# A change to a kernel

A Trainium2 kernel in raw Bass. Each change is traced through the code before it is run; then its result is given, and at the end why.

## The inputs

From the reference program:

~~~python
kernel_name = 'mk_adaln_attn_ffn_d2_seqx_r4_9a46e1'
~~~

The reference program's inputs, by name, type and shape:

~~~text
x: float32 [8, 512, 256]
cond_512: float32 [8, 128]
itok_BxS_0_999: int32 [8, 512]
itok_BxS_0_4: int32 [8, 512]
cond_64: float32 [8, 64]
fside_Bx32_0: float32 [8, 32]
mask_BxS_ik0: int32 [8, 512]
L0_cond_k_aff_w: float32 [256, 128]
L0_cond_k_aff_b: float32 [256]
L0_cond_k_w: float32 [256, 256]
L0_cond_k_b: float32 [256]
L0_cond_o_aff_w: float32 [256, 128]
L0_cond_o_aff_b: float32 [256]
L0_cond_o_w: float32 [256, 256]
L0_cond_o_b: float32 [256]
L0_attn_w_qkv: float32 [768, 256]
L0_attn_b_qkv: float32 [768]
L0_attn_w1_write: float32 [64, 256]
L0_attn_w2_write: float32 [64, 256]
L0_attn_w1_read: float32 [64, 256]
L0_attn_w2_read: float32 [64, 256]
L0_attn_w_out: float32 [256, 256]
L0_attn_b_out: float32 [256]
L0_attn_decay_logits: float32 [16]
L0_attn_bias_scale: float32 [16]
L0_cond2_pw_g: float32 [250, 256]
L0_cond2_pw_b: float32 [250, 256]
L0_cond2_cp_g: float32 [5, 256]
L0_cond2_cp_b: float32 [5, 256]
L0_cond2_tm_g: float32 [5, 256]
L0_cond2_tm_b: float32 [5, 256]
L0_cond2_ms_g: float32 [3, 256]
L0_cond2_ms_b: float32 [3, 256]
L0_cond2_mem_W1: float32 [128, 256]
L0_cond2_mem_b1: float32 [256]
L0_cond2_mem_W2: float32 [256, 256]
L0_cond2_mem_b2: float32 [256]
L0_cond2_mem_g: float32 [256]
L0_cond2_mem_be: float32 [256]
L0_cond2_noi_W1: float32 [64, 256]
L0_cond2_noi_b1: float32 [256]
L0_cond2_noi_W2: float32 [256, 256]
L0_cond2_noi_b2: float32 [256]
L0_cond2_noi_g: float32 [256]
L0_cond2_noi_be: float32 [256]
L0_cond2_res_W1: float32 [32, 256]
L0_cond2_res_b1: float32 [256]
L0_cond2_res_W2: float32 [256, 256]
L0_cond2_res_b2: float32 [256]
L0_cond2_res_g: float32 [256]
L0_cond2_res_be: float32 [256]
L0_cond2_int_W1: float32 [1536, 256]
L0_cond2_int_b1: float32 [256]
L0_cond2_int_W2: float32 [256, 256]
L0_cond2_int_b2: float32 [256]
L0_cond2_int_g: float32 [256]
L0_cond2_int_be: float32 [256]
L0_cond2_aw: float32 [6]
L0_ffn_Wr: float32 [256, 8]
L0_ffn_br: float32 [8]
L0_ffn_W1: float32 [8, 256, 1024]
L0_ffn_b1: float32 [8, 1024]
L0_ffn_W2: float32 [8, 1024, 256]
L0_ffn_b2: float32 [8, 256]
L1_cond_down_project: float32 [256, 64]
L1_cond_down_gamma: float32 [128, 64]
L1_cond_down_beta: float32 [128, 64]
L1_cond_up_project: float32 [64, 256]
L1_cond_up_gamma: float32 [128, 256]
L1_cond_up_beta: float32 [128, 256]
L1_attn_Wq: float32 [256, 256]
L1_attn_bq: float32 [256]
L1_attn_Wk: float32 [256, 256]
L1_attn_bk: float32 [256]
L1_attn_Wv: float32 [256, 256]
L1_attn_bv: float32 [256]
L1_attn_Wo: float32 [256, 256]
L1_attn_bo: float32 [256]
L1_attn_orf: float32 [64, 16]
L1_cond2_W_dec: float32 [128, 7710]
L1_cond2_b_dec: float32 [7710]
L1_cond2_V: float32 [30, 256]
L1_ffn_weight_q: int8 [256, 256]
L1_ffn_weight_scale: float32 [256]
L1_ffn_bias: float32 [256]
~~~

## The kernel

This version passes the check below. Parts that the changes do not touch are left out, as marked.

~~~python
from contextlib import ExitStack
import numpy as np
import concourse.bass as bass
from concourse import mybir
F32 = mybir.dt.float32
BF16 = mybir.dt.bfloat16
I32 = mybir.dt.int32
I8 = mybir.dt.int8
U32 = mybir.dt.uint32
ALU = mybir.AluOpType
ACT = mybir.ActivationFunctionType
X = mybir.AxisListType.X
P = 128
B, S, D = 8, 512, 256
T = S // P
K2 = D // P
H, DH = 16, 16
HG = 4
E, CAP, HID = 8, 80, 1024
SLOTS = E * CAP
ROWS = B * CAP
ST = ROWS // P
KH = HID // P
M = 64
LN_EPS = 1e-5
MASKED = 1.0e30
LARGE = 3.0e38
ROUND = 12582912.0
NOFF = 6
KR = 30
# ... lines 31 to 33 left out
AT = {"var1": -5, "z": -4, "h1": -3, "h1b": 0, "var2": 1, "kx": 0, "h2": 3,
      "x": -5, "kxmm": -4, "t": 1, "h": 8, "s": 12, "u": 15, "y": 21, "f": 27, "pos": 36, "disp": 46,
      "pair": 3, "full": 18, "turn1": 55}
def offsets(fields):
    out, at = {}, 0
    for name, n in fields:
        out[name] = (at, at + n)
        at += n
    return out, at
def spread(ap, at, n, step=0):
    dims = [list(d) for d in ap.ap]
    dims.insert(at, [step, n])
    return bass.AP(ap.tensor, ap.offset, dims)
def program(nc, a, out, scratch_kind="Internal", parts="ABC"):
    R0, n0 = offsets(ROWS0)
    R1, n1 = offsets(ROWS1)
    x1_d = nc.dram_tensor("x1_d", [B, P, T, D], F32, kind=scratch_kind).ap()
    gate_d = nc.dram_tensor("gate_d", [B, P, 4 * T], F32, kind=scratch_kind).ap()
    buf_d = nc.dram_tensor("buf_d", [E, P, K2, B, CAP], F32, kind=scratch_kind).ap()
    y_d = nc.dram_tensor("y_d", [E * ROWS, D], F32, kind=scratch_kind).ap()
    prow_d = nc.dram_tensor("prow_d", [B, 2 * D + 2 * M + 2 * D], F32, kind=scratch_kind).ap()
    wdec_d = nc.dram_tensor("wdec_d", [B, P, K2, D], F32, kind=scratch_kind).ap()
    PR = {"demk": (0, D), "dg": (D, D + M), "db": (D + M, D + 2 * M), "ug": (D + 2 * M, 2 * D + 2 * M),
          "ub": (2 * D + 2 * M, 3 * D + 2 * M), "bias": (3 * D + 2 * M, 4 * D + 2 * M)}
    top = ExitStack()
    with top:
        def sb_in(ctx, name, shape, dt=F32):
            return ctx.enter_context(nc.sbuf_tensor(name, shape, dt))
        bank = [top.enter_context(nc.psum_tensor(f"bank{i}", [P, 512], F32)) for i in range(8)]
        ident = sb_in(top, "ident", [P, P])
        pcol = sb_in(top, "pcol", [P, B, 8])
        eps_ln = sb_in(top, "eps_ln", [P, 2])
        class Sems:
            def __init__(self, ctx, prefix):
                self.ctx, self.prefix, self.by = ctx, prefix, {}
            def __call__(self, name):
                if name not in self.by:
                    self.by[name] = self.ctx.enter_context(nc.semaphore(f"{self.prefix}_{name}"))
                return self.by[name]
            def clear(self):
                nums = [s.num for s in self.by.values()]
                nc.all_engine_barrier(sems_to_clear=range(min(nums), max(nums) + 1))
        def chain_of(eng, sem):
            n = [0]
            def done(ins):
                n[0] += 1
                ins.then_inc(sem, 1)
                return n[0]
            def settle():
                eng.wait_ge(sem, n[0])
            return done, settle
        if True:
            l0 = ExitStack()
            with l0:
                sb = lambda name, shape, dt=F32: sb_in(l0, name, shape, dt)
                kow = sb("kow", [P, 2, K2, D])
                wqk = sb("wqk", [P, K2, 2 * D])
                wvl = sb("wvl", [P, K2, 2 * D])
                wout = sb("wout", [P, K2, D])
# ... lines 93 to 110 left out
                with st:
# ... lines 112 to 147 left out
                    NG = 4
# ... lines 149 to 152 left out
                    UT_BANK = (0, 1, 2, 7)
                    sctx = ExitStack()
                    with sctx:
                        s = Sems(sctx, "s0")
                        with nc.Block() as block:
                            @block.sync
                            def _(sp):
                                for dst, name in ((cond, "cond"), (affw, "affw"), (affb, "affb"), (kow, "kow"),
                                                  (dlr, "dlr"), (cst, "cst"), (ident, "ident")):
                                    sp.dma_start(dst[:], a[name]).then_inc(s("load1"), 16)
                                sp.dma_start(rows[:], spread(a["rows0"], 0, P)).then_inc(s("load1"), 16)
                                for dst, name in ((posd, "posd"), (low, "low"), (w1all, "w1all"), (m1, "m1"), (m2, "m2"),
                                                  (ib1, "ib1"), (wqk, "wqk")):
                                    sp.dma_start(dst[:], a[name]).then_inc(s("load2"), 16)
                                sp.dma_start(mrow[:], spread(a["mrow"], 0, B)).then_inc(s("load2"), 16)
# ... lines 168 to 191 left out
                            def _(pool):
                                pool.memset(ones[:], 1.0).then_inc(s("ones_ok"), 1)
                                pool.memset(eps_ln[:, 0:1], LN_EPS).then_inc(s("ones_ok"), 1)
                                pool.memset(eps_ln[:, 1:2], 1e-8).then_inc(s("ones_ok"), 1)
                            @block.tensor
                            def _(pe):
                                pe.wait_ge(s("load1"), 128)
                                for w in range(2):
                                    for m in range(K2):
                                        mm = pe.matmul(bank[0][:, (w * K2 + m) * B:(w * K2 + m + 1) * B], affw[:, w, m, :],
                                                       cond[:, 0, :], start=True, stop=True)
                                mm.then_inc(s("style_mm"), 1)
                                pe.wait_ge(s("sq_ok"), 2)
# ... lines 205 to 214 left out
                                for j, k in enumerate((P, 64, 32)):
                                    mm = pe.matmul(bank[3 + j][0:B, 0:D], cond[0:k, j, :], m1[0:k, j, :], start=True, stop=True)
                                    mm.then_inc(s("m1_mm"), 1)
                                pe.wait_ge(s("load3"), 80)
                                for m in range(K2):
                                    for k in range(KR):
                                        mm = pe.matmul(bank[6 + m][:, k * B:(k + 1) * B], wdc[:, k, m * P:(m + 1) * P],
                                                       cond[:, 0, :], start=True, stop=True)
                                mm = pe.matmul(bank[7][0:KR, D:D + B], wdc[:, :, D], cond[:, 0, :], start=True, stop=True)
                                mm.then_inc(s("u_mm"), 1)
                                pe.wait_ge(s("g1_ok"), 1)
                                pe.wait_ge(s("u_ok"), 1)
                                for j in range(3):
                                    for m in range(K2):
                                        mm = pe.transpose(bank[6][:, (j * K2 + m) * B:(j * K2 + m + 1) * B],
                                                          g1[:, j, m * P:(m + 1) * P], ident[0:B, 0:B])
                                mm.then_inc(s("g1t_mm"), 1)
                                pe.wait_ge(s("dem_sq"), 1)
                                for g in range(NG):
                                    for n in range(4 * g, 4 * g + 4):
                                        mm = pe.transpose(bank[UT_BANK[g]][0:KR, (n % 4) * P:(n % 4 + 1) * P], uu[:, n % K2, n // K2, :], ident[:, :])
                                    mm.then_inc(s("ut_mm"), 1)
                                pe.wait_ge(s("g1t_ok"), 1)
# ... lines 238 to 242 left out
                                pe.wait_ge(s("ut_ok"), NG)
                                pe.matmul(bank[7][0:B, 0:D], ul[:, :], vv[:, :], start=True, stop=True).then_inc(s("brow_mm"), 1)
                                for n in range(B * K2):
                                    if n >= 3:
                                        pe.wait_ge(s("wde_ok"), n - 2)
                                    pe.matmul(bank[n % 3][:, 0:D], ut[:, n // 4, (n % 4) * P:(n % 4 + 1) * P], vv[:, :], start=True, stop=True)\
                                        .then_inc(s("wde_mm"), 1)
                                pe.wait_ge(s("g2_ok"), 1)
                                for j in range(3):
                                    for m in range(K2):
                                        mm = pe.transpose(bank[6][:, (j * K2 + m) * B:(j * K2 + m + 1) * B],
                                                          g2[:, j, m * P:(m + 1) * P], ident[0:B, 0:B])
                                mm.then_inc(s("g2t_mm"), 1)
                                pe.wait_ge(s("g2t_ok"), 1)
# ... lines 257 to 265 left out
                                for n in range(2):
                                    mm = pe.matmul(bank[3 + n][0:B, 0:hw], cond[:, 0, :], dgu[:, n * hw:(n + 1) * hw],
                                                   start=True, stop=True)
                                mm.then_inc(s("dgu_mm"), 1)
                            @block.scalar
# ... lines 271 to 302 left out
                            def _(dve):
# ... lines 304 to 342 left out
                                done(dve.tensor_tensor(wint[:, 0:K2, :], wint[:, 0:K2, :], w1all[:, 8:10, :], ALU.add))
                                done(dve.tensor_scalar(wqk[:, :, 0:D], wqk[:, :, 0:D], -0.25, None, ALU.mult))
                                b0 = R0["bs"][0]
                                done(dve.tensor_scalar(rows[:, b0:b0 + H], rows[:, b0:b0 + H], -1.0, None, ALU.mult))
# ... lines 347 to 426 left out
                NPR = 4
# ... lines 428 to 431 left out
                NKB = 4 * (T - 1) + T + 1
                kk = sb("kk", [P, HG, NKB * P])
                def blocks(g, at, n):
                    ap = kk[:, g, at * P:(at + 1) * P]
                    return ap if n == 1 else bass.AP(ap.tensor, ap.offset, [list(ap.ap[0]), [(T + 1) * P, n], list(ap.ap[-1])])
                tiles_of = lambda src, n: src[:, 0:P] if n == 1 else src[:, 0:n * P].rearrange("p (n k) -> p n k", k=P)
                KEYS = ((0, 4, 4), (1, 4, 3), (4, 3, 0), (8, 2, 1), (12, 1, 2))
# ... lines 439 to 468 left out
                N = len(units)
                long_before = [sum(i == T - 1 for _, i in units[0:u]) for u in range(N)]
                QK_BANK = (4, 5, 0, 1)
                PARTS = ((0, 5), (5, 9))
                SIDE = (6, 7)
                def iteration(b1, b2, b3):
                    lctx = ExitStack()
                    with lctx:
                        s = Sems(lctx, "a")
                        def started(*streams):
                            return [[g, next(g)] for g in streams]
                        def advance(streams, slot):
                            for pair in streams:
                                while pair[1] is not None and pair[1] <= slot:
                                    pair[1] = next(pair[0], None)
                        def interleave(unit, streams):
                            for u in range(0, N, 2):
                                if b2 is not None:
                                    unit(u)
                                advance(streams, u)
                                advance(streams, u + 1)
                            assert all(due is None for _, due in streams)
                        with nc.Block() as block:
# ... lines 492 to 518 left out
                                def gather(src, dst, k):
                                    for t in range(T):
                                        if k:
                                            pool.wait_ge(s(f"gath{t}"), 16 * k)
                                        pool.indirect_dma_start(
                                            out=dst[:, t, :], out_offset=None, in_=src,
                                            in_offset=bass.IndirectOffsetOnAxis(ap=ids[:, k * T + t:k * T + t + 1].bitcast(U32), axis=0))\
                                            .then_inc(s(f"gath{t}"), 16)
# ... lines 527 to 587 left out
                            def _(pe):
                                def token_stream():
# ... lines 590 to 604 left out
                                    for m in range(K2):
                                        for t in range(T):
                                            mm = pe.transpose(bank[SIDE[m]][:, t * P:(t + 1) * P], nA1[:, t, m * P:(m + 1) * P], ident[:])
                                        mm.then_inc(s("aT_mm"), 1)
                                    yield AT["turn1"] + 2
# ... lines 610 to 615 left out
                                def router_stream():
                                    srcs = ((x1, None, "x"), (gb[:, :, 2 * D:3 * D], "tt_ok", "t"), (nB, "h_ok", "h"),
                                            (gac[:, :, 0:D], "ss_ok", "s"))
                                    for n, (src, ready, at) in enumerate(srcs):
# ... lines 620 to 625 left out
                                        for m in range(K2):
                                            for t in range(T):
                                                mm = pe.transpose(bank[SIDE[m]][:, t * P:(t + 1) * P], src[:, t, m * P:(m + 1) * P], ident[:])
                                            mm.then_inc(s("cat_mm"), 1)
                                    yield AT["u"]
# ... lines 631 to 649 left out
                                    for m in range(K2):
                                        for t in range(T):
                                            mm = pe.transpose(bank[SIDE[m]][:, t * P:(t + 1) * P], nB[:, t, m * P:(m + 1) * P], ident[:])
                                        mm.then_inc(s("fT_mm"), 1)
                                    yield AT["f"] + 2
# ... lines 655 to 665 left out
                                                           start=(j == 0), stop=(j == t))
                                    mm.then_inc(s("pos_mm"), 1)
                                    w = SLOTS // 2
                                    for m in range(K2):
                                        for c in range(2):
                                            yield AT["disp"] + 3 * m + c
                                            pe.wait_ge(s("disp_ok"), T)
                                            if m:
                                                pe.wait_ge(s("bf_ok"), c + 1)
                                            for t in range(T):
                                                mm = pe.matmul(bank[SIDE[c]][:, 0:w], nB[:, t, m * P:(m + 1) * P],
                                                               disp[:, t, c * w:(c + 1) * w], start=(t == 0), stop=(t == T - 1))
                                            mm.then_inc(s("bf_mm"), 1)
                                now = lambda m, t: cT[:, m, 1 + t * P:1 + (t + 1) * P]
                                before = lambda m, t: cT[:, m, t * P:(t + 1) * P]
                                def project_lines():
                                    pe.wait_ge(s("c0_ok"), 1)
                                    for t in range(T):
                                        for lo, hi, at in ((0, 448, now), (448, 512, before)):
                                            for m in range(K2):
                                                mm = pe.matmul(bank[t][:, lo:hi], at(m, t), wvl[:, m, lo:hi],
                                                               start=(m == 0), stop=(m == K2 - 1))
                                        mm.then_inc(s("vl_mm"), 1)
                                def project():
                                    for t in range(T):
                                        if t >= 2:
                                            pe.wait_ge(s("vl_ok"), t - 1)
                                        for m in range(K2):
                                            mm = pe.matmul(bank[QK_BANK[t]][:], now(m, t), wqk[:, m, :], start=(m == 0), stop=(m == K2 - 1))
                                        mm.then_inc(s("qk_mm"), 1)
                                def turn_features():
                                    pe.wait_ge(s("vl_ok"), T)
                                    pe.wait_ge(s("qk_ok"), 1)
                                    pe.wait_ge(s("pad_ok"), 1)
                                    for g in range(HG):
                                        for side in range(2):
                                            n = 2 * g + side
                                            if g >= 2:
                                                pe.wait_ge(s(f"qkT_ok{g % 2}"), side + 1)
                                            for t in range(T):
                                                src = qk[:, t, side, HG * g:HG * g + HG, :].rearrange("p h r -> p (h r)")
                                                mm = pe.transpose(bank[n % 4][:, t * P:(t + 1) * P], src, ident[:])
                                            mm.then_inc(s("qkT_mm"), 1)
                                    pe.wait_ge(s("qkT_ok0"), 4)
                                    pe.wait_ge(s("qkT_ok1"), 4)
                                    pe.wait_ge(s("v_ok"), 1)
                                    pe.wait_ge(s("gap_ok"), 1)
                                def row_of(u):
                                    return units[u][0] // HG, 32 * (units[u][0] % HG)
                                def incidence(u):
                                    i = units[u][1]
                                    g, r = row_of(u)
                                    k = long_before[u]
                                    if k >= 2:
                                        pe.wait_ge(s("inc_used"), k - 1)
                                    if k % 2:
                                        pe.wait_ge(s("inc_mm"), k)
                                    if u == N // 2 + 4 * T:
                                        pe.wait_ge(s("att_ok"), 1)
                                    pe.matmul(bank[2][:, (k % 2) * P:(k % 2 + 1) * P], qT[r:r + 32, g, i * P:(i + 1) * P],
                                              kk[r:r + 32, g, (NKB - 1) * P:NKB * P], start=True, stop=True)\
                                        .then_inc(s("inc_mm"), 1)
                                def logits(u):
                                    i = units[u][1]
                                    g, r = row_of(u)
                                    n = min(i + 2, T) * P
                                    pe.matmul(bank[u % 2][:, 0:n], qT[r:r + 32, g, i * P:(i + 1) * P],
                                              kk[r:r + 32, g, T * i * P:T * i * P + n], start=True, stop=False)
                                def mask(u):
                                    i = units[u][1]
                                    pe.matmul(bank[u % 2][:, i * P:(i + 1) * P], identb[:], negb[:], start=False, stop=True)\
                                        .then_inc(s("score_mm"), 1)
                                def scores(u):
                                    if u >= 2:
                                        pe.wait_ge(s("max_ok"), u)
                                    if units[u][1] == T - 1:
                                        incidence(u)
                                    logits(u)
                                    logits(u + 1)
                                    if units[u][1] == T - 1:
                                        incidence(u + 1)
                                    mask(u)
                                    mask(u + 1)
                                def turn(u):
                                    h, i = units[u]
                                    pe.wait_ge(s("exp_ok"), u + 1)
                                    if u >= 2:
                                        pe.wait_ge(s("prT_ok"), u - 1)
                                    for j in range(i + 1):
                                        mm = pe.transpose(bank[3 + u % 2][:, j * P:(j + 1) * P], pr[:, u % NPR, j * P:(j + 1) * P], ident[:])
                                    mm.then_inc(s("turn_mm"), 1)
                                def values(u):
                                    i = units[u][1]
                                    pe.wait_ge(s("prT_ok"), u + 2)
                                    if u == N // 2:
                                        pe.wait_ge(s("raw_ok"), 1)
                                    for j in range(i + 1):
                                        for x in range(2):
                                            p, c = units[u + x][0] // 2, units[u + x][0] % 2
                                            r = 32 * (p % HG)
                                            mm = pe.matmul(bank[5][r:r + 32, i * P:(i + 1) * P], vp[:, j, p, DH * c:DH * c + 2 * DH],
                                                           prT[:, (u + x) % 3, j * P:(j + 1) * P], start=(c == 0 and j == 0), stop=(c == 1 and j == i))
                                    mm.then_inc(s("val_mm"), 1)
                                def turn_sums(c):
                                    pe.wait_ge(s("rinv_ok"), c + 1)
                                    pe.wait_ge(s("inc_used"), H // 2 + 4 if c == 0 else H)
                                    for t in range(T):
                                        mm = pe.transpose(bank[2][0:H // 2, t * P:(t + 1) * P], rinv[:, t, 8 * c:8 * c + 8], ident[:])
                                    mm.then_inc(s("rT_mm"), 1)
                                def broadcast_sums(c):
                                    pe.wait_ge(s("rT_ok"), c + 1)
                                    pe.matmul(bank[2][:], sel[:], rT, start=True, stop=True).then_inc(s("rb_mm"), 1)
                                def unit(u):
                                    if u + 2 < N:
                                        scores(u + 2)
                                    turn(u)
                                    turn(u + 1)
                                    if u:
                                        values(u - 2)
                                    if u == N // 2 + 4:
                                        turn_sums(0)
                                    if u == N // 2 + 6:
                                        broadcast_sums(0)
                                side = started(*[g() for g, on in ((router_stream, b3), (token_stream, b1)) if on is not None])
                                if b2 is not None:
                                    project_lines()
                                    project()
                                advance(side, AT["kxmm"])
                                if b2 is not None:
                                    turn_features()
                                    scores(0)
                                interleave(unit, side)
                                if b2 is not None:
                                    turn_sums(1)
                                    values(N - 2)
                                    broadcast_sums(1)
                                    pe.wait_ge(s("att_ok"), 2)
                                    for c in range(2):
                                        for t in (2 * c, 2 * c + 1):
                                            for m in range(K2):
                                                mm = pe.matmul(bank[c][:, (t % 2) * D:(t % 2 + 1) * D], aT2[:, m, t * P:(t + 1) * P],
                                                               wout[:, m, :], start=(m == 0), stop=(m == K2 - 1))
                                        mm.then_inc(s("out_mm"), 1)
                            @block.scalar
                            def _(act):
                                done, settle = chain_of(act, s("act_own"))
                                def token_stream():
                                    yield AT["kx"]
                                    act.wait_ge(s("kx_half"), 1)
                                    act.copy(kx[:, :, D:2 * D], kx[:, :, 0:D]).then_inc(s("kx_dup"), 1)
                                    yield AT["full"] + 2
                                    act.wait_ge(s("ex_in"), 1)
                                    act.activation(ex[:], ex[:], ACT.Exp, scale=0.25).then_inc(s("ex_ok"), 1)
                                    yield AT["turn1"] + 1
                                    for m in range(K2):
                                        act.wait_ge(s("aT_mm"), m + 1)
                                        act.copy(aT1[:, m, :], bank[SIDE[m]][:]).then_inc(s("aT_ok"), 1)
                                    yield AT["turn1"] + 3
                                    act.wait_ge(s("wk_ok"), 1)
                                    if b2 is not None:
                                        act.wait_ge(s("qk_mm"), T)
                                    for o in range(K2):
                                        act.wait_ge(s("c_mm"), o + 1)
                                        act.activation(cT[:, o, 1:S + 1], bank[SIDE[o]][:], ACT.Identity,
                                                       bias=obcol[:, o:o + 1], scale=pc1[:, 4 + o:5 + o])
                                def router_stream():
                                    sd = lambda n: act.activation(mv[:, :, 2:3], mv[:, :, 1:2], ACT.Sqrt, bias=eps_ln[:, 0:1])\
                                        .then_inc(s(f"sd{n}"), 1)
                                    def out_of_bank(n):
                                        for m in range(K2):
                                            act.wait_ge(s("cat_mm"), 2 * n + m + 1)
                                            act.copy(cat[:, 2 * n + m, :], bank[SIDE[m]][:]).then_inc(s("cat_ok"), 1)
                                    yield AT["x"]
                                    act.wait_ge(s("var1"), 1)
                                    sd(1)
                                    yield AT["kxmm"]
                                    out_of_bank(0)
                                    yield AT["var2"]
                                    act.wait_ge(s("var2"), 1)
                                    sd(2)
                                    yield AT["t"] + 1
                                    out_of_bank(1)
                                    yield AT["h"] + 1
                                    out_of_bank(2)
                                    yield AT["s"] + 1
                                    out_of_bank(3)
                                    yield AT["u"] + 5
                                    for o in range(K2):
                                        act.wait_ge(s("u_mm"), o + 1)
                                        act.activation(aT3[:, o, :], bank[SIDE[o]][:], ACT.Silu, bias=pc3[:, 6 + o:7 + o]).then_inc(s("u_ok"), 1)
                                    yield AT["y"] + 3
                                    act.wait_ge(s("var3"), 1)
                                    sd(3)
                                    yield AT["f"] + 1
                                    for m in range(K2):
                                        act.wait_ge(s("fT_mm"), m + 1)
                                        act.copy(hT[:, m, :], bank[SIDE[m]][:]).then_inc(s("fT_ok"), 1)
                                    yield AT["f"] + 4
                                    act.wait_ge(s("re_in"), 1)
                                    act.activation(pe8[:, 0], pe8[:, 0], ACT.Exp).then_inc(s("re_ok"), 1)
                                    w = SLOTS // 2
                                    for n in range(4):
                                        yield AT["disp"] + 3 * (n // 2) + n % 2 + 1
                                        act.wait_ge(s("bf_mm"), n + 1)
                                        act.copy(bfT[:, n // 2, (n % 2) * w:(n % 2 + 1) * w], bank[SIDE[n % 2]][:, 0:w]).then_inc(s("bf_ok"), 1)
                                def exps(u):
                                    h, i = units[u]
                                    n = (i + 1) * P
                                    act.wait_ge(s("max_ok"), u + 1)
                                    act.activation(pr[:, u % NPR, 0:n], pr[:, u % NPR, 0:n], ACT.Exp, scale=-1.0, bias=nmin[:, u % 4:u % 4 + 1],
                                                   accum_out=rsum[:, i, h:h + 1]).then_inc(s("exp_ok"), 1)
                                def turned(u):
                                    n = (units[u][1] + 1) * P
                                    act.wait_ge(s("turn_mm"), u + 1)
                                    if u >= 3:
                                        act.wait_ge(s("val_mm"), (u - 3) // 2 + 1)
                                    act.copy(prT[:, u % 3, 0:n], bank[3 + u % 2][:, 0:n]).then_inc(s("prT_ok"), 1)
                                def raw_out(c):
                                    act.wait_ge(s("val_mm"), (c + 1) * N // 4)
                                    act.copy(aT2[:, c, :], bank[5][:]).then_inc(s("raw_ok"), 1)
                                def sums_out(c):
                                    act.wait_ge(s("rT_mm"), c + 1)
                                    act.copy(rT, bank[2][0:H // 2, :]).then_inc(s("rT_ok"), 1)
                                def unit(u):
                                    for x in (u, u + 1):
                                        if x + 2 < N:
                                            exps(x + 2)
                                        turned(x)
                                    if u == N // 2:
                                        raw_out(0)
                                    if u == N // 2 + 4:
                                        sums_out(0)
# ... lines 898 to 929 left out
                            def _(dve):
                                done, settle = chain_of(dve, s("dve_own"))
                                def token_weights():
                                    done(dve.tensor_copy(pc1[:], pcol[:, b1, :]))
                                    settle()
                                    for m in range(K2):
                                        done(dve.tensor_scalar(wk[:, m, :], kow[:, 0, m, :], pc1[:, m:m + 1], None, ALU.mult))
                                        dve.tensor_scalar(wo[:, m, :], kow[:, 1, m, :], pc1[:, 2 + m:3 + m], None, ALU.mult)
                                    settle()
                                    dve.wait_ge(s("x_in"), 32)
                                    dve.tensor_tensor(wk, wk, spread(demk, 1, K2), ALU.mult).then_inc(s("wk_ok"), 1)
# ... lines 941 to 981 left out
                                def moments(src, var):
                                    for t in range(T):
                                        done(dve.bn_stats(stat[:, t, :], src[:, t, :]))
                                    settle()
                                    for t in range(T):
                                        last = dve.bn_aggr(mv[:, t, 0:2], stat[:, t, :])
                                    last.then_inc(s(var), 1)
                                def normed(dst, src, sd, ready=None):
                                    dve.wait_ge(s(sd), 1)
                                    done(dve.reciprocal(mv[:, :, 3:4], mv[:, :, 2:3]))
                                    settle()
                                    for t in range(T):
                                        ins = dve.tensor_scalar(dst[:, t, :], src[:, t, :], mv[:, t, 0:1], mv[:, t, 3:4],
                                                                ALU.subtract, ALU.mult)
                                        ins.then_inc(s(ready), 1) if ready else done(ins)
                                    if ready:
                                        dve.wait_ge(s(ready), T)
                                    else:
                                        settle()
                                def affine(dst, src, gain, off, second, ready):
                                    done(dve.tensor_tensor(dst[:], src, gain, ALU.mult))
                                    yield second
                                    settle()
                                    dve.tensor_tensor(dst[:], dst[:], off, ALU.add).then_inc(s(ready), 1)
                                    dve.wait_ge(s(ready), 1)
# ... lines 1007 to 1138 left out
                                def invert(c):
                                    dve.wait_ge(s("exp_ok"), (c + 1) * N // 2)
                                    dve.reciprocal(rinv[:, :, 8 * c:8 * c + 8], rsum[:, :, 8 * c:8 * c + 8]).then_inc(s("rinv_ok"), 1)
                                def divide(c):
                                    dve.wait_ge(s("raw_ok"), c + 1)
                                    dve.wait_ge(s("rb_mm"), c + 1)
                                    dve.tensor_tensor(aT2[:, c, :], aT2[:, c, :], bank[2][:], ALU.mult).then_inc(s("att_ok"), 1)
# ... lines 1146 to 1169 left out
                                def unit(u):
                                    if u + 2 < N:
                                        biases(u + 2)
                                    if u == N // 2:
                                        invert(0)
                                    if u == N // 2 + 6:
                                        divide(0)
# ... lines 1177 to 1206 left out
        def expert_loop():
            ctx = ExitStack()
            with ctx:
# ... lines 1210 to 1217 left out
                W = ROWS // 2
                PER = 4
# ... lines 1220 to 1227 left out
                                def store(k):
                                    sp.dma_start(y_d.rearrange("(e t p) d -> e p t d", p=P, t=ST)[PER * e4 + k], yy[:, k % 2])\
                                        .then_inc(s(f"y_out{k % 2}"), 16)
# ... lines 1231 to 1269 left out
                            def _(act):
                                for k in range(PER):
                                    act.wait_ge(s(f"w1_in{k % 2}"), 48 * (k // 2 + 1))
                                    if k:
                                        act.wait_ge(s("y_mm"), ST * k)
                                    for n in range(2 * KH):
                                        act.wait_ge(s("h_mm"), k * 2 * KH + n + 1)
                                        act.activation(hid[:, n // 2, (n % 2) * W:(n % 2 + 1) * W], bank[n % 4][:, 0:W], ACT.Relu,
                                                       bias=eb1[:, k % 2, n // 2:n // 2 + 1]).then_inc(s("h_ok"), 1)
                            @block.vector
                            def _(dve):
                                for k in range(PER):
                                    dve.wait_ge(s(f"w2_in{k % 2}"), 32 * (k // 2 + 1))
                                    if k >= 2:
                                        dve.wait_ge(s(f"y_out{k % 2}"), 16 * (k // 2))
                                    for t in range(ST):
                                        n = k * ST + t
                                        dve.wait_ge(s("y_mm"), n + 1)
                                        dve.tensor_tensor(yy[:, k % 2, t, :], bank[4 + n % 4][:, 0:D], eb2[:, k % 2, :], ALU.add)\
                                            .then_inc(s("y_ok"), 1)
# ... lines 1290 to 1292 left out
        if "C" in parts:
            layer1(nc, a, out, bank, ident, sb_in, Sems, chain_of, x1_d, gate_d, y_d, prow_d, wdec_d, PR, R1, n1)
ST_IN, ST_DN, ST_UP, ST_QK = range(4)
ST_V, ST_KF = ST_QK + 2, ST_QK + 3
POOL_KF = (0, 2, 3, 5, 7)
QK_OUT = (2, 3, 0, 1, 2, 3)
ST_KV, ST_KVT, ST_O, ST_OT, ST_X3, ST_X3T, ST_Y, ST_Q, ST_ACC, STAGES = range(ST_KF + 4, ST_KF + 14)
def layer1(nc, a, out, bank, ident, sb_in, Sems, chain_of, x1_d, gate_d, y_d, prow_d, wdec_d, PR, R1, n1):
    NP = H // 2
    V1 = DH + 1
    l1 = ExitStack()
    with l1:
# ... lines 1305 to 1320 left out
        LANES = 2
# ... lines 1322 to 1340 left out
        def in_stages(s, program):
            live = [program(n, lane_bufs[n], lambda name, n=n: s(f"{name}_{n}")) for n in range(LANES)]
            due = [next(g) for g in live]
            for stage in range(STAGES):
                for n, g in enumerate(live):
                    while due[n] is not None and due[n] <= stage:
                        due[n] = next(g, None)
            assert due == [None] * LANES
        def fetch_rows(sp, v, s, b):
            sp.dma_start(v["gi"][:].rearrange("p k t -> p (k t)"), gate_d[b]).then_inc(s("gi_in"), 16)
            sp.dma_start(v["x2"], x1_d[b]).then_inc(s("x_in"), 16)
        def row_numbers(dve, v, s):
            dve.wait_ge(s("gi_in"), 16)
            dve.tensor_copy(v["gidx"][:], v["gi"][:, 2:4, :]).then_inc(s("idx_ok"), 1)
        def gather_rows(pool, v, s):
            pool.wait_ge(s("idx_ok"), 1)
            for k in range(2):
                for t in range(T):
                    pool.indirect_dma_start(out=v["yg"][:, k, t, :], out_offset=None, in_=y_d,
                                            in_offset=bass.IndirectOffsetOnAxis(ap=v["gidx"][:, k, t:t + 1].bitcast(U32), axis=0))\
                        .then_inc(s(f"y_in{k}{t}"), 16)
        def gathered(pool, s):
            for k in range(2):
                for t in range(T):
                    pool.wait_ge(s(f"y_in{k}{t}"), 16)
                    pool.dma_reset(range(s(f"y_in{k}{t}").num, s(f"y_in{k}{t}").num + 1))
        def combine(dve, v, s):
            dve.wait_ge(s("x_in"), 16)
            for k in range(2):
                for t in range(T):
                    dve.wait_ge(s(f"y_in{k}{t}"), 16)
                    if k:
                        dve.wait_ge(s("x2_sum"), t + 1)
                    dve.scalar_tensor_tensor(v["x2"][:, t, :], v["yg"][:, k, t, :], v["gi"][:, k, t:t + 1], v["x2"][:, t, :],
                                             ALU.mult, ALU.add).then_inc(s("x2_sum"), 1)
# ... lines 1376 to 1381 left out
                def _(sp):
                    for n in range(LANES):
                        fetch_rows(sp, lane_bufs[n], lane_sems[n], n)
                    loads = [(dup, "dup"), (upp, "upp"), (wqs, "wqs"), (wkv, "wkv"), (wo1, "wo1"), (qscol, "qscol"), (kcol, "kcol"), (orfk, "orfk"),
                             (nrmk, "nrmk"), (orfq, "orfq"), (identb, "identb"), (wq8, "wq8")]
                    for dst, name in loads:
                        sp.dma_start(dst[:], a[name]).then_inc(s("load"), 16)
                    sp.dma_start(rows[:], spread(a["rows1"], 0, P)).then_inc(s("load"), 16)
                    sp.wait_ge(s("load"), 16 * (len(loads) + 1))
                @block.gpsimd
                def _(pool):
                    for n in range(LANES):
                        gather_rows(pool, lane_bufs[n], lane_sems[n])
                    for n in range(LANES):
                        gathered(pool, lane_sems[n])
                @block.vector
                def _(dve):
                    for n in range(LANES):
                        row_numbers(dve, lane_bufs[n], lane_sems[n])
                    dve.wait_ge(s("load"), 16 * 13)
                    dve.tensor_copy(wqb[:], wq8[:].bitcast(I8)).then_inc(s("w_ok"), 1)
                    for w in (orfk[:], orfq[0:32, :], orfq[64:96, :]):
                        dve.tensor_scalar(w, w, 0.5, None, ALU.mult).then_inc(s("w_ok"), 1)
                    for n in range(LANES):
                        combine(dve, lane_bufs[n], lane_sems[n])
            s.clear()
        def body(b2, more):
            sctx = ExitStack()
            with sctx:
                s = Sems(sctx, "c")
                with nc.Block() as block:
# ... lines 1413 to 1453 left out
                    def _(pe):
                        def lane(n, v, s):
                            bk = v["bank"]
                            def transposes(src, name, eye=ident, of=lambda b: b[:]):
                                for m in range(K2):
                                    for t in range(T):
                                        mm = pe.transpose(of(bk[m])[:, t * P:(t + 1) * P], src[:, t, m * P:(m + 1) * P], eye[:])
                                    mm.then_inc(s(name), 1)
                            def tokens_major(lhs, w, name):
                                for t in range(T):
                                    for m in range(K2):
                                        mm = pe.matmul(bk[2 + t // 2][:, (t % 2) * D:(t % 2 + 1) * D], lhs[:, m, t * P:(t + 1) * P], w[:, m, :],
                                                       start=(m == 0), stop=(m == K2 - 1))
                                mm.then_inc(s(name), 1)
# ... lines 1468 to 1477 left out
                            for m in range(K2):
                                pe.matmul(bk[m][:], v["wup"][:, m * P:(m + 1) * P], v["dT"][:], start=True, stop=True).then_inc(s("up_mm"), 1)
                            yield ST_QK
                            pe.wait_ge(s("hc_ok"), 2)
# ... lines 1482 to 1493 left out
                            for t in range(T):
                                for m in range(K2):
                                    mv = pe.matmul(bk[2 + t // 2][:, (t % 2) * D:(t % 2 + 1) * D], v["hcT"][:, m, t * P:(t + 1) * P],
                                                   wkv[:, 1, m, :], start=(m == 0), stop=(m == K2 - 1))
                                    mm = pe.matmul(bk[0][:, (2 * t + m) * 8:(2 * t + m + 1) * 8], v["k2"][:, m, t * P:(t + 1) * P], nrmk[:],
                                                   start=True, stop=True)
                            mv.then_inc(s("v_mm"), 1)
                            mm.then_inc(s("kn_mm"), 1)
                            for i in range(8):
# ... lines 1503 to 1507 left out
                                if i >= 2:
                                    pe.wait_ge(s("kf_sub"), i - 1)
                                pe.matmul(bk[(1, 3)[i % 2]][:], v["kT"][:, m, t * P:(t + 1) * P], orfk[:], start=True, stop=True)\
                                    .then_inc(s("kf_mm"), 1)
                                j, r = i // 2, 64 * (i % 2)
                                if i >= 2:
                                    pe.wait_ge(s("qf_in"), i - 1)
                                dst = bk[(2, 0)[i % 2]][:]
                                pe.matmul(dst, orfq[r:r + 64, :], v["qs"][r:r + 64, j, :], start=True, stop=True).then_inc(s("qf_mm"), 1)
                            yield ST_KV
                            pe.wait_ge(s("kf_ok"), len(POOL_KF))
# ... lines 1519 to 1527 left out
                            for i in range(NP):
                                mm = pe.transpose(bk[1][:, i * 2 * V1:(i + 1) * 2 * V1], v["kvT"][:, i * P:(i + 1) * P], ident[0:2 * V1, 0:2 * V1])
                            mm.then_inc(s("kvt_mm"), 1)
                            yield ST_O
                            pe.wait_ge(s("kv_ok"), 1)
                            pe.wait_ge(s("qf_ok"), NP)
                            for t in range(T):
                                for i in range(NP):
                                    mm = pe.matmul(bk[t][:, i * 2 * V1:(i + 1) * 2 * V1], v["qf"][:, i, t * P:(t + 1) * P], v["kv"][:, i, :],
                                                   start=True, stop=True)
                                mm.then_inc(s("o_mm"), 1)
                            yield ST_OT
# ... lines 1540 to 1599 left out
                    def _(dve):
                        def lane(n, v, s):
# ... lines 1602 to 1682 left out
                            settle()
                            done(dve.tensor_reduce(ab[:, 0, :], yq[:], X, ALU.max, apply_absolute_value=True))
                            settle()
                            done(dve.tensor_scalar(ab[:, 1, :], ab[:, 0, :], 1e-6, 1.0 / 127.0, ALU.max, ALU.mult))
# ... lines 1687 to 1703 left out
        with nc.Fori(0, B // LANES - 1) as b2:
            body(b2, True)
        body(B // LANES - 1, False)
def layouts(i):
    f = np.float32
    def tiles(w):
        return w.reshape(-1, P, w.shape[1]).transpose(1, 0, 2)
    def padded(w, rows=P):
        o = np.zeros((rows,) + w.shape[1:], w.dtype)
        o[:w.shape[0]] = w
        return o
# ... lines 1715 to 1727 left out
    bqkv = i["L0_attn_b_qkv"]
    o["wqk"] = tiles(wqkv[:, 0:2 * D])
    o["wvl"] = tiles(np.concatenate([wqkv[:, 2 * D:]] + [i[f"L0_attn_{k}"].T for k in
                                    ("w1_read", "w2_read", "w2_write", "w1_write")], 1))
# ... lines 1732 to 1740 left out
    o["cst"] = np.stack([q, P - q, (r < DH), (r >= DH) & (r < DH + NOFF), (r >= DH + NOFF) & (r < DH + 2 * NOFF),
                         0 * q, 0 * q, 0 * q], 1).astype(f)
    o["ident"] = np.eye(P, dtype=f)
    o["identb"] = np.eye(P, dtype=mybir.dt.np(BF16))
    dist = q[:, None] - q[None, :]
# ... lines 1746 to 1797 left out
def kernel(**inputs):
    import concourse.bacc as bacc
    from concourse.bass_utils import run_bass_kernel_spmd
    nc = bacc.Bacc("TRN2", target_bir_lowering=False, num_devices=1)
    arrays = {f"in_{k}": v for k, v in layouts({k: np.asarray(v) for k, v in inputs.items()}).items()}
    a = {k[3:]: nc.dram_tensor(k, v.shape, mybir.dt.from_np(v.dtype), kind="ExternalInput").ap() for k, v in arrays.items()}
    out = nc.dram_tensor("out_0", (B, S, D), F32, kind="ExternalOutput").ap()
    program(nc, a, out)
    r = run_bass_kernel_spmd(nc, [arrays], core_ids=[0])
    return r.results[0]["out_0"]
~~~

## The check

Each version is built for the chip and then run in the instruction-level simulator with its race detector on. The run must end, and the outputs must be finite and agree with the reference within bounds. A version can fail by a data race, a semaphore race, a deadlock, NaN or inf, wrong values, a read of memory that it has not written, or a refusal by the build. The simulator fills memory that was never written with NaN and refuses most reads of bytes that still belong to an earlier tile.

## Change 1, to the kernel above

~~~diff
--- before.py
+++ after.py
@@ -748,9 +748,11 @@
                                     mask(u + 1)
                                 def turn(u):
                                     h, i = units[u]
-                                    pe.wait_ge(s("exp_ok"), u + 1)
                                     if u >= 2:
                                         pe.wait_ge(s("prT_ok"), u - 1)
+                                    if u % 2 == 0:
+                                        pe.matmul(bank[3 + u % 2][:, 0:2 * P], ident[:], wqk[:, 0, 0:2 * P], start=True, stop=True)
+                                    pe.wait_ge(s("exp_ok"), u + 1)
                                     for j in range(i + 1):
                                         mm = pe.transpose(bank[3 + u % 2][:, j * P:(j + 1) * P], pr[:, u % NPR, j * P:(j + 1) * P], ident[:])
                                     mm.then_inc(s("turn_mm"), 1)
~~~

### Trace

1. The diff has one hunk, inside the tensor engine's `turn(u)`.
   - `pe.wait_ge(s("exp_ok"), u + 1)` moves from the top to just before the transposes.
   - For even `u`, a new `pe.matmul` writes `bank[3 + u % 2][:, 0:2 * P]`. This is always `bank[3]`, columns 0 to 255. The stationary operand is `ident` and the moving operand is `wqk[:, 0, 0:2 * P]`. It has `start=True, stop=True` and no increment.
   - Semaphores `exp_ok` and `prT_ok` keep their wait values.

2. Are the operands legal? `ident` is `[P, P]` in F32 and `wqk` is `[P, K2, 2 * D]`, F32 by the default of `sb`. The slice `wqk[:, 0, 0:256]` is `[128, 256]`, contiguous inside a row of 512. Contraction is 128, M is 128 and N is 256, so the output is `[128, 256]` fp32, or 1 KiB of a 2 KiB bank. The argument order (output, stationary, moving) is that of `project`. Both operands lie in SBUF and the output is in PSUM.

3. Who writes those operands? `wqk` arrives by `(wqk, "wqk")` on `load2` and is scaled by `dve.tensor_scalar(wqk[:, :, 0:D], ...)` in the setup block. `project` already reads `wqk[:, m, :]` in every iteration that runs `unit`, before the first `turn`. `ident` is read by `turn_features` just before. `wqk` is allocated on `l0`, outside the setup's inner contexts. No printed line writes either during attention, so the bytes are finite and stable.

4. Is `bank[3]` free at `u = 0`, where no `prT_ok` wait is made? Its earlier users are `project_lines` at t = 3 and `turn_features` at n = 3 and n = 7. The first is covered by `pe.wait_ge(s("vl_ok"), T)` before the transposes that overwrite it. After n = 7 come `pe.wait_ge(s("qkT_ok0"), 4)` and `pe.wait_ge(s("qkT_ok1"), 4)`. Groups 1 and 3, which use banks 2 and 3, belong to `qkT_ok1`: two sides each make 4. The increments are in the left-out features code. The printed waits for g >= 2 use `side + 1`, which fits one increment per turned bank. These waits precede `scores(0)`, hence `turn(0)`.

5. Is it free at `u = 2`? The reader of the earlier contents is `turned(0)`: `act.copy(prT[:, u % 3, 0:n], bank[3 + u % 2][:, 0:n]).then_inc(s("prT_ok"), 1)`. The wait is `prT_ok >= 1`, retained ahead of the new matmul. The increment sits on the copy itself, so it marks completion. At `u = 32` the wait is 31, meaning `turned(0)` to `turned(30)` are done; the last bank 3 reader is `turned(30)`. At `u = 62` the wait is 61, covering `turned(60)`. `turned(61)` may be running, but it reads `bank[4]`, which the new matmul never touches. No PSUM collision arises.

6. Did the old position of `exp_ok` guard anything in the bank? `exps(u)` reads and writes `pr`, `nmin` and `rsum`, all outside bank 3. The transposes read `pr[:, u % NPR, ...]` and still follow `exp_ok >= u + 1`. That use is intact.

7. Can the swap of waits deadlock? Between the two waits the engine only issues a matmul without increment, and the transposes need both values as before. `turned(u - 2)` depends on `turn_mm >= u - 1`, posted by the earlier `turn(u - 2)`. `exps(u)` depends on `max_ok`, fed by scores issued in an earlier trip or before `interleave`. No new edge appears.

8. Does the dummy product leak into results? With i = 0, a transpose would overwrite only columns 0 to 127, leaving dummy values in 128 to 255. The copy takes `0:n` with `n = (i + 1) * P`, exactly the columns transposed for any i. The transposes already overwrite bank 3 over columns whose bits earlier transposes set, so they do not add onto the dummy either.

9. Is the write order between matmul and transposes safe? Both are on TensorE, both use all 128 rows, and the Trainium skill's TensorE page states that matmuls start and complete in program order. Row tiles do not differ.

10. Does `start=True` disturb open groups? Per the Trainium skill's PSUM page, the cleared zero region is the one bank and the quadrants written. `values` accumulates in bank 5, scores in banks 0 and 1, the incidence in bank 2, side streams in 6 and 7. Only bank 3 is cleared, and no group is open there.

11. No fault was found. The riskiest access is the early write of bank 3, closed by `pe.wait_ge(s("prT_ok"), u - 1)` and, at `u = 0`, by the two `qkT_ok` waits. The matmul only adds TensorE work whose result is overwritten or unread. The forecast is that the version passes.

Verdict before the run: it passes the check (chance of passing: 95 in 100).

### Result

The version passed the check. It also gave the right result on a Trainium2 chip.

## Why change 1 passed

A near version failed with a data race:

~~~text
PsumBankConflict: PSUM bank conflict (core 0): DVE READ(bank2) and the earlier PE WRITE(bank2) both use PSUM bank 2, partitions 0-31, and nothing orders them: the earlier instruction is PE instruction #244 and engine DVE is only synchronized with PE instructions through #235.
Prior Instruction I-847 :  PE Matmult out=[dt.float32@bank2_set+256:[[512, 128], [1, 256]]] in=[dt.float32@wqk_set:[[1024, 128], [1, 256]], dt.float32@ident_set:[[128, 128], [1, 128]]] start_tensor_calc=True stop_tensor_calc=True tile_size=(128, 128) tile_position=(0, 0) 
[cut]
~~~

From that version to this one:

~~~diff
--- before.py
+++ after.py
@@ -749,7 +749,9 @@
                                 def turn(u):
                                     h, i = units[u]
-                                    pe.wait_ge(s("exp_ok"), u + 1)
                                     if u >= 2:
                                         pe.wait_ge(s("prT_ok"), u - 1)
+                                    if u % 2 == 0:
+                                        pe.matmul(bank[3 + u % 2][:, 0:2 * P], ident[:], wqk[:, 0, 0:2 * P], start=True, stop=True)
+                                    pe.wait_ge(s("exp_ok"), u + 1)
                                     for j in range(i + 1):
                                         mm = pe.transpose(bank[3 + u % 2][:, j * P:(j + 1) * P], pr[:, u % NPR, j * P:(j + 1) * P], ident[:])
@@ -776,6 +778,4 @@
                                     pe.wait_ge(s("rT_ok"), c + 1)
                                     pe.matmul(bank[2][:], sel[:], rT, start=True, stop=True).then_inc(s("rb_mm"), 1)
-                                def keep_busy():
-                                    pe.matmul(bank[2][:, 2 * P:4 * P], ident[:], wqk[:, 0, 0:2 * P], start=True, stop=True)
                                 def unit(u):
                                     if u + 2 < N:
@@ -785,6 +785,4 @@
                                     if u:
                                         values(u - 2)
-                                    if u < N // 2 or u >= N // 2 + 16:
-                                        keep_busy()
                                     if u == N // 2 + 4:
                                         turn_sums(0)
~~~

The added product is a second TensorE writer of `bank[3]`, whose reader is ScalarE: `act.copy(prT[:, u % 3, 0:n], bank[3 + u % 2][:, 0:n])`, with `prT_ok` on that copy. The easiest way to break it was to write before the copy from two units earlier had finished. The retained `pe.wait_ge(s("prT_ok"), u - 1)` stands ahead of the product. At `u = 2` it needs 1, so `turned(0)` is done. At `u = 0`, where it is skipped, the waits for `qkT_ok0` and `qkT_ok1` at 4 end the features' use of the bank. On the other side, `turned(u)` waits for `turn_mm` at `u + 1`, which is posted by a transpose issued after the product.

The near version's `keep_busy()` wrote `bank[2][:, 2 * P:4 * P]` with no wait of its own for a reader of bank 2. The message names that product exactly: `bank2_set+256`, 256 columns, from `wqk_set` and `ident_set`. DVE read bank 2 with PE instruction #244 not ordered against it; DVE was synchronized only through #235. The message is cut before the reading instruction. `divide` reads `bank[2][:]` only behind `rb_mm`, so the reader is likely the unprinted use of the `incidence` result, which lies in columns 0 to 255. Disjoint columns do not help: the message and the Trainium skill's PSUM page both judge by bank and partitions. Removing `keep_busy()` removes the pair; the product now goes to bank 3, behind a wait on that bank's own reader.

The deciding rule, from the PSUM page and the message, is that two engines on one bank and quadrant must be ordered.

The trace in hindsight. The forecast was right. Step 5 decided it, with step 4 for `u = 0`; both counts hold on recount: groups 1 and 3 with two sides give 4, and `u = 32` and `u = 62` wait for 31 and 61.

Step 4 rests on unseen `qkT_ok` increments. Step 8 takes `i = 0` from the left-out `units`. Its ground for overwriting holds: the passing kernel already turns `pr` into bank 3 every two units, over columns that earlier transposes wrote, and its values are right, so these transposes do not add. The right values in the simulator and on the chip agree. The steps name the wait of `turned` for `turn_mm` only against deadlock, in step 7, and not as the later side of the order, which the printed code supplies. The chip run, not the simulator pass, speaks for the chip.

To carry over. When a result-less matmul is added to keep TensorE busy, find every other engine that reads or writes its PSUM bank in the same quadrant, whatever the columns, and check that a wait that shows that access complete, or an all-engine barrier that drains, stands before the matmul, also on the first trip where a guarded wait is skipped, and that the next other engine to read or write the bank in that quadrant waits for an increment on the matmul itself or on a matmul, transpose or drain issued after it, or comes behind such a barrier.
